# A change to a kernel

A Trainium2 kernel in raw Bass. Each change is traced through the code before it is run; then its result is given, and at the end why.

## The inputs

From the reference program:

~~~python
kernel_name = 'mk_audio_tower_d2_tok_audfeat512_r4_a16ca2'
~~~

The reference program's inputs, by name, type and shape:

~~~text
x: float32 [8, 64, 750]
L0_tok_weight: float32 [128, 64, 9]
L0_tok_bias: float32 [128]
L0_attn_delta_w: float32 [128, 128]
L0_attn_qkv_w: float32 [128, 128]
L0_attn_g1: float32 [16]
L0_attn_g2: float32 [16]
L0_attn_g3: float32 [16]
L0_ffn_Wg: float32 [128, 16]
L0_ffn_bg: float32 [16]
L0_ffn_We: float32 [16, 128, 128]
L0_ffn_be: float32 [16, 128]
L1_attn_Wq: float32 [128, 128]
L1_attn_Wk: float32 [128, 128]
L1_attn_Wv: float32 [128, 128]
L1_attn_Wb: float32 [128, 128]
L1_attn_Wo: float32 [128, 128]
L1_attn_ln_g: float32 [128]
L1_attn_ln_b: float32 [128]
L1_ffn_W_hash: float32 [4, 128]
L1_ffn_W1: float32 [64, 128, 512]
L1_ffn_b1: float32 [64, 512]
L1_ffn_W2: float32 [64, 512, 128]
L1_ffn_b2: float32 [64, 128]
~~~

## The kernel

This version passes the check below. Parts that the changes do not touch are left out, as marked.

~~~python
import numpy as np
import concourse.bass as bass
from concourse import mybir
from contextlib import ExitStack
FP32 = mybir.dt.float32
BF16 = mybir.dt.bfloat16
I32 = mybir.dt.int32
ALU = mybir.AluOpType
ACT = mybir.ActivationFunctionType
AX = mybir.AxisListType
B, CIN, L = 8, 64, 750
D, H, F = 128, 8, 16
TT, NT = 125, 6
NTILES = B * NT
HALF = L // 2
# ... lines 16 to 18 left out
G = 2
# ... lines 20 to 35 left out
    def sbuf(self, name, shape, dt=FP32):
        return self.stack.enter_context(self.nc.sbuf_tensor(f"{self.stage}_{name}", shape, dt))
# ... lines 38 to 40 left out
def convolution(nc, io, h, stats, psum, ident):
    with Memory(nc, "conv") as m:
# ... lines 43 to 52 left out
        with nc.Block() as block:
# ... lines 54 to 68 left out
            def _(pe):
                pe.wait_ge(loaded, 80)
                pe.wait_ge(padded, 4)
                with pe.Fori(0, B // 2) as i:
                    for u in range(2):
                        pe.wait_ge(conv_free, 2 * i + (u + 1))
                        for half in range(2):
                            for j in range(PAIRS):
                                rows = 128 if j < PAIRS - 1 else 64
                                mm = nc.tensor.matmul(
                                    psum[2 * u + half][:, 0:HALF], wconv[0:rows, j, :],
                                    xpad[0:rows, bass.ds(2 * i + u, 1), half * HALF + 2 * j:half * HALF + 2 * j + HALF],
                                    start=(j == 0), stop=(j == PAIRS - 1))
                        mm.then_inc(conv_ready, 1)
                    for u in range(2):
                        pe.wait_ge(hT_ready, 2 * (2 * i + u) + 2)
                        pe.wait_ge(turned_free, 2 * i + (u + 1))
                        for t in range(NT):
                            mm = nc.tensor.transpose(psum[4 + 2 * u + t // 3][0:TT, (t % 3) * D:(t % 3 + 1) * D],
                                                     hT[:, u, t * TT:(t + 1) * TT], ident[:])
                        mm.then_inc(turned_ready, 1)
            @block.scalar
            def _(act):
                act.sem_inc(conv_free, 2)
                with act.Fori(0, B // 2) as i:
                    for u in range(2):
                        act.wait_ge(conv_ready, 2 * i + (u + 1))
                        act.wait_ge(hT_free, 2 * i + (u + 1))
                        for half in range(2):
                            ins = nc.scalar.activation(hT[:, u, half * HALF:(half + 1) * HALF],
                                                       psum[2 * u + half][:, 0:HALF], ACT.Identity, bias=cbias[:])
# ... lines 100 to 123 left out
class Chain:
    def __init__(self, eng, sem, base=0, anchor=None):
        self.eng, self.sem, self.base, self.n, self.anchor = eng, sem, base, 0, anchor
    def add(self, ins):
        ins.then_inc(self.sem, 1)
        self.n += 1
    def settle(self):
        self.eng.wait_ge(self.sem, self.base + self.n)
        if self.anchor is not None:
            self.eng.sem_inc(self.anchor, 1)
    def link(self, ins):
        self.add(ins)
        self.settle()
def spread(scalars, n):
    rows, tiles = scalars.shape
    return scalars.unsqueeze(2).broadcast_to([rows, tiles, n])
# ... lines 140 to 148 left out
    chain.link(nc.vector.scalar_tensor_tensor(out=var, in0=tmp, scalar=0.25, in1=var, op0=ALU.mult, op1=ALU.add))
# ... lines 150 to 173 left out
def head_vectors(nc, io, h, mean, rstd, n3, dmax, pieces_dram, psum, ident, block_ones):
    with Memory(nc, "heads") as m:
# ... lines 176 to 202 left out
        def two_banks(bank):
            return [psum[bank][:, 0:HALF], psum[bank + 1][:, 0:HALF]]
        def split(eng, chain, source, rest, out, first):
            high, middle, low = (out[:, first + k, :] for k in range(PIECES))
# ... lines 207 to 210 left out
        with nc.Block() as block:
# ... lines 212 to 227 left out
            def _(pe):
                pe.wait_ge(setup, 1)
                with pe.Fori(0, B // 2) as i:
                    for u in range(2):
                        pe.wait_ge(xn_ready, 2 * i + (u + 1))
                        pe.wait_ge(dmax_ready, 2 * i + (u + 1))
                        for t in range(NT):
                            mm = nc.tensor.transpose(psum[4 * u + t // 3][:, (t % 3) * TT:(t % 3 + 1) * TT],
                                                     xn[0:TT, u, t, :], ident[0:TT, 0:TT])
                        mm.then_inc(xnT_psum, 1)
                    for u in range(2):
                        pe.wait_ge(xnT_ready, 2 * (2 * i + u) + 2)
                        pe.wait_ge(n3_ready, 2 * i + (u + 1))
                        for half in range(2):
                            mm = nc.tensor.matmul(psum[4 * u + 2 + half][:, 0:HALF], wT[:],
                                                  xnT[:, u, half * HALF:(half + 1) * HALF], start=True, stop=True)
                        mm.then_inc(w_psum, 1)
                    for u in range(2):
                        pe.wait_ge(sq_ready, 2 * (2 * i + u) + 2)
                        for half in range(2):
                            mm = nc.tensor.matmul(psum[4 * u + half][:, 0:HALF], block_ones[:],
                                                  sq[:, u, half * HALF:(half + 1) * HALF], start=True, stop=True)
                        mm.then_inc(ms_psum, 1)
                    for u in range(2):
                        pe.wait_ge(n_ready, 2 * i + (u + 1))
                        for t in range(NT):
                            mm = nc.tensor.transpose(psum[4 * u + 2 + t // 3][0:TT, (t % 3) * D:(t % 3 + 1) * D],
                                                     nT[:, u, t * TT:(t + 1) * TT], ident[:])
                        mm.then_inc(n3_psum, 1)
                        pe.wait_ge(n2_ready, 2 * i + (u + 1))
                        for half in range(2):
                            mm = nc.tensor.matmul(psum[4 * u + half][:, 0:HALF], bound_w[:],
                                                  sq[:, u, half * HALF:(half + 1) * HALF], start=True, stop=True)
                        mm.then_inc(bound_psum, 1)
            @block.scalar
            def _(act):
                act.wait_ge(setup, 1)
                with act.Fori(0, B // 2) as i:
                    for u in range(2):
                        act.wait_ge(xnT_psum, 2 * i + (u + 1))
                        for half in range(2):
                            nc.scalar.activation(xnT[:, u, half * HALF:(half + 1) * HALF],
                                                 psum[4 * u + half][:, 0:HALF], ACT.Identity).then_inc(xnT_ready, 1)
                    for u in range(2):
                        act.wait_ge(w_psum, 2 * i + (u + 1))
                        for half in range(2):
                            nc.scalar.activation(sq[:, u, half * HALF:(half + 1) * HALF],
                                                 psum[4 * u + 2 + half][:, 0:HALF], ACT.Square).then_inc(sq_ready, 1)
                    for u in range(2):
                        act.wait_ge(ms_psum, 2 * i + (u + 1))
                        for half in range(2):
                            nc.scalar.activation(rms[:, u, half * HALF:(half + 1) * HALF],
                                                 psum[4 * u + half][:, 0:HALF], ACT.Sqrt, bias=eps[:]).then_inc(rms_ready, 1)
# ... lines 281 to 292 left out
                        pool.sem_inc(nT_free, 1)
            @block.vector
            def _(dve):
                setup_chain = Chain(dve, dve_chain)
                dve.wait_ge(loaded, 64)
                dve.sem_inc(dmax_ready, 2)
                dve.sem_inc(n3_ready, 2)
                setup_chain.link(nc.vector.memset(eps[:], RMS_EPS))
                setup_chain.link(nc.vector.tensor_tensor(wT[:], wT[:], wTd[:], ALU.add))
                setup_chain.link(nc.vector.tensor_tensor(pcol[:], gcols[:, 0:1], gcols[:, 1:2], ALU.mult))
                setup_chain.link(nc.vector.tensor_scalar(pcol[:], pcol[:], F ** -0.5, None, ALU.mult))
                setup_chain.link(nc.vector.tensor_scalar(pabs[:], pcol[:], -1.0, None, ALU.mult))
                setup_chain.link(nc.vector.tensor_tensor(pabs[:], pabs[:], pcol[:], ALU.max))
                setup_chain.link(nc.vector.tensor_scalar(bound_w[:], block_ones[:], pabs[:], float(F), ALU.mult, ALU.mult))
                dve.sem_inc(setup, 1)
                with dve.Fori(0, B // 2) as i:
                    chain = Chain(dve, dve_chain, setup_chain.n + i * 24)
                    for u in range(2):
                        for t in range(NT):
                            col = (2 * i + u) * NT + t
                            chain.add(nc.vector.tensor_scalar(
                                xn[0:TT, u, t, :], h[0:TT, bass.ds(col, 1), :], mean[0:TT, bass.ds(col, 1)],
                                rstd[0:TT, bass.ds(col, 1)], ALU.subtract, ALU.mult))
                        chain.settle()
                        dve.sem_inc(xn_ready, 1)
                    for u in range(2):
                        dve.wait_ge(rms_ready, 2 * (2 * i + u) + 2)
                        chain.link(nc.vector.reciprocal(rms[:, u, :], rms[:, u, :]))
                        dve.wait_ge(nT_free, 2 * i + (u + 1))
                        for half in range(2):
                            cols = slice(half * HALF, (half + 1) * HALF)
                            ins = nc.vector.tensor_tensor(nT[:, u, cols], psum[4 * u + 2 + half][:, 0:HALF],
                                                          rms[:, u, cols], ALU.mult)
                            chain.add(ins)
                        chain.settle()
                        dve.sem_inc(n_ready, 1)
                        nc.vector.tensor_tensor(sq[:, u, :], nT[:, u, :], nT[:, u, :], ALU.mult).then_inc(n2_ready, 1)
                    for u in range(2):
                        dve.wait_ge(pieces_free, 2 * i + (u + 1))
                        split(nc.vector, chain, nT[:, u, :], rest[:, 0, u, :], pieces[:, u], 0).then_inc(a_split, 1)
                        dve.wait_ge(n3_psum, 2 * i + (u + 1))
                        for k in range(2):
                            ins = nc.vector.tensor_tensor(
                                n3[0:TT, bass.ds((2 * i + u) * NT + 3 * k, 3), :],
                                psum[4 * u + 2 + k][0:TT, 0:3 * D].rearrange("p (t d) -> p t d", d=D),
                                g3row[0:TT, :].unsqueeze(1).broadcast_to([TT, 3, D]), ALU.mult)
                        ins.then_inc(n3_ready, 1)
                        dve.wait_ge(bound_psum, 2 * i + (u + 1))
                        for half in range(2):
                            ins = nc.vector.tensor_reduce(dmax2[:, bass.ds(2 * (2 * i + u) + half, 1)],
                                                          psum[4 * u + half][:, 0:HALF], AX.X, ALU.max)
                        ins.then_inc(dmax_ready, 1)
                        dve.wait_ge(a_split, 2 * i + (u + 1))
                    assert chain.n == 24
                dve.wait_ge(dmax_ready, B + 2)
                nc.vector.tensor_reduce(dmax[:], dmax2[:].rearrange("p (b k) -> p b k", k=2), AX.X, ALU.max).then_inc(setup, 1)
def attention(nc, io, h, stats, n3, dmax, pieces_dram, psum_banks, psum, ident, ones):
    EBUFS = 3
    with Memory(nc, "att") as m:
        piece_a = m.sbuf("piece_a", [KROWS, G, 4, L], BF16)
        piece_b = m.sbuf("piece_b", [KROWS, G, 4, L], BF16)
        w2 = m.sbuf("w2", [128, G, D])
        w2d = m.sbuf("w2d", [128, G, D])
        head_start = m.sbuf("head_start", [128, H])
        dsel = m.sbuf("dsel", [128, B, H])
        guard = m.sbuf("guard", [128, B * H])
        e = m.sbuf("e", [128, EBUFS, 4, L])
        z = m.sbuf("z", [128, EBUFS, 4])
# ... lines 361 to 366 stand in the diff
        guard_psum = m.sem("guard_psum")
        ab_ready = [m.sem(f"ab_ready{g}") for g in range(G)]
        ab_free = [m.sem(f"ab_free{g}") for g in range(G)]
        att_ready, att_free, e_ready, e_free = (m.sem(s) for s in ("att_ready", "att_free", "e_ready", "e_free"))
        values_ready, scales_ready, scaleT_psum, scaleT_free = (
            m.sem(s) for s in ("values_ready", "scales_ready", "scaleT_psum", "scaleT_free"))
        y_psum, y_free, ys_ready, out_psum, out_free = (
            m.sem(s) for s in ("y_psum", "y_free", "ys_ready", "out_psum", "out_free"))
        dve_chain, dve_done = m.sem("dve_chain"), m.sem("dve_done")
# ... lines 376 to 381 stand in the diff
            with eng.Fori(1, B) as b:
                body(b, False)
        with nc.Block() as block:
            @block.sync
            def _(sp):
                sp.dma_start(w2[:], io["w_qkv_rows"]).then_inc(loaded, 16)
                sp.dma_start(w2d[:], io["w_delta_rows"]).then_inc(loaded, 16)
                sp.dma_start(head_start[:], io["head_start"]).then_inc(loaded, 16)
                with sp.Fori(0, B) as b:
                    for g in range(G):
                        sp.wait_ge(ab_free[g], b + 1)
                        for dst, which in ((piece_a, [0, 0, 1, 1, 0, 2]), (piece_b, [3, 4, 3, 4, 5, 3])):
                            for k, piece in enumerate(which):
                                src = pieces_dram[bass.ds(b, 1), piece, g * 64:(g + 1) * 64, :]
                                sp.dma_start(dst[k * F:(k + 1) * F, g, :, :],
                                             src.rearrange("o (q f) t -> f (o q) t", f=F)).then_inc(ab_ready[g], 16)
            @block.tensor
            def _(pe):
                pe.wait_ge(setup, 1)
                nc.tensor.matmul(psum[6][:, 0:B * H], ones[:], dsel[:].rearrange("p b h -> p (b h)"),
                                 start=True, stop=True).then_inc(guard_psum, 1)
                pe.sem_inc(ab_free[0], 1)
                pe.sem_inc(ab_free[1], 1)
                pe.wait_ge(setup, 2)
                def scores(b, s, q):
                    g, j = divmod(s, NT)
                    if j == 0 and q == 0:
                        pe.wait_ge(ab_ready[g], 192 * b + 192)
                    pe.wait_ge(att_free, 4 * SETS * b + (4 * s + q + 1))
                    for half in range(2):
                        mm = nc.tensor.matmul(psum[2 * (q % 2) + half][0:TT, 0:HALF],
                                              piece_a[:, g, q, j * TT:(j + 1) * TT],
                                              piece_b[:, g, q, half * HALF:(half + 1) * HALF], start=True, stop=True)
                    mm.then_inc(att_ready, 1)
                    if j == NT - 1 and q == 3:
                        pe.wait_ge(att_ready, 4 * SETS * b + (4 * s + q + 1))
                        pe.sem_inc(ab_free[g], 1)
                def weigh(b, s, k):
                    j = s % NT
                    half, lo, hi = CUTS[k]
                    if j == 0:
                        if k % 2 == 1:
                            lo = hi
                        else:
# ... lines 426 to 496 stand in the diff
                                e[0:TT, s % EBUFS, q, :].rearrange("p (a t) -> p a t", a=2),
                                psum_banks[0:TT, 2 * (q % 2):2 * (q % 2) + 2, 0:HALF], ACT.Exp,
                                bias=guard[0:TT, bass.ds(H * b + 4 * g + q, 1)],
                                accum_out=z[0:TT, s % EBUFS, q:q + 1]).then_inc(att_free, 1)
            @block.vector
            def _(dve):
                chain = Chain(dve, dve_chain)
                dve.wait_ge(loaded, 48)
                chain.link(nc.vector.memset(scales[:], 1.0))
                chain.link(nc.vector.tensor_tensor(w2[:], w2[:], w2d[:], ALU.add))
                chain.link(nc.vector.tensor_tensor(dsel[:], dmax[:].unsqueeze(2).broadcast_to([128, B, H]),
                                                   head_start[:].unsqueeze(1).broadcast_to([128, B, H]), ALU.mult))
# ... lines 509 to 515 stand in the diff
                    dve.wait_ge(scaleT_psum, G * b + (g + 1))
                    for half in range(2):
                        chain.add(nc.vector.tensor_copy(scaleT[:, half * HALF:(half + 1) * HALF],
# ... lines 519 to 531 stand in the diff
                    dve.wait_ge(out_psum, b + 1)
                    for k in range(2):
                        rows = h[0:TT, bass.ds(b * NT + 3 * k, 3), :]
                        chain.add(nc.vector.tensor_tensor(rows, rows, psum[6 + k][0:TT, 0:3 * D].rearrange(
                            "p (t d) -> p t d", d=D), ALU.add))
                    chain.settle()
                    dve.sem_inc(out_free, 1)
                def statistics(b, chain):
                    for t in range(NT):
                        chain.add(nc.vector.bn_stats(stats[0:TT, bass.ds(b * NT + t, 1), :],
                                                     h[0:TT, bass.ds(b * NT + t, 1), :]))
                    chain.settle()
                def weights(b, s, chain):
# ... lines 545 to 551 stand in the diff
                    z_inv = rz[0:TT, slot, :].unsqueeze(2).broadcast_to([TT, 4, F])
                    chain.link(nc.vector.tensor_tensor(values[0:TT, slot, :, 1, :], v, z_inv, ALU.mult))
                    dve.sem_inc(values_ready, 1)
                    chain.link(nc.vector.tensor_copy(scales[0:TT, g, j, :, 0, :], z_inv))
                    dve.sem_inc(scales_ready, 1)
                counted = []
# ... lines 558 to 575 stand in the diff
                    else:
                        assert chain.n == per_batch
                end_of_batch = 2 + 2 + 2 + NT
                per_batch = 4 * SETS + 4 + end_of_batch
                batches(dve, body)
# ... lines 581 to 587 stand in the diff
    for t in range(NT):
        col = batch * NT + t
        chain.add(nc.vector.tensor_scalar(
            xn[0:TT, t, :], h[0:TT, bass.ds(col, 1), :], mean[0:TT, bass.ds(col, 1)],
            rstd[0:TT, bass.ds(col, 1)], ALU.subtract, ALU.mult))
    chain.settle()
def expert_of_batch(nc, io, h, stats, mean, rstd, psum, ident, ones):
    NE = 16
    with Memory(nc, "expert_of_batch") as m:
        xn = m.sbuf("xn", [128, 2, NT, D])
        xnT = m.sbuf("xnT", [128, B, L])
        sums = m.sbuf("sums", [128, B, 2])
        wg = m.sbuf("wg", [128, NE])
        bg = m.sbuf("bg", [1, NE])
        scores = m.sbuf("scores", [1, B, NE])
        best = m.sbuf("best", [1, B])
        picks = m.sbuf("picks", [1, B, NE])
        countdown = m.sbuf("countdown", [1, NE])
        gate = m.sbuf("gate", [1, B])
        index = m.sbuf("index", [1, B], I32)
        gates = m.sbuf("gates", [128, B])
        w_sel = m.sbuf("w_sel", [128, B, D])
        b_sel = m.sbuf("b_sel", [1, B, D])
        w_gated = m.sbuf("w_gated", [128, 2, D])
        b_gated = m.sbuf("b_gated", [1, 2, D])
        xT = m.sbuf("xT", [128, 2, L])
        loaded, xn_ready, xnT_psum, xnT_ready, scores_psum = (
            m.sem(s) for s in ("loaded", "xn_ready", "xnT_psum", "xnT_ready", "scores_psum"))
        dve_chain, exp_in, exp_out, index_ready, picked, gates_psum = (
            m.sem(s) for s in ("dve_chain", "exp_in", "exp_out", "index_ready", "picked", "gates_psum"))
        gates_ready, gated_ready, xT_ready, xT_free, y_psum, y_free = (
            m.sem(s) for s in ("gates_ready", "gated_ready", "xT_ready", "xT_free", "y_psum", "y_free"))
        with nc.Block() as block:
            @block.sync
            def _(sp):
                sp.dma_start(wg[:], io["moe0_wg"]).then_inc(loaded, 16)
                sp.dma_start(bg[:], io["moe0_bg"]).then_inc(loaded, 16)
                sp.dma_start(countdown[:], io["countdown"]).then_inc(loaded, 16)
                sp.wait_ge(index_ready, 1)
                for b in range(B):
                    e = sp.value_load(index[0:1, b:b + 1], min_val=0, max_val=NE - 1)
                    sp.dma_start(w_sel[:, b, :], io["moe0_we"][bass.ds(e, 1), :, :].rearrange("o p n -> p (o n)")
                                 ).then_inc(picked, 16)
                    sp.dma_start(b_sel[:, b, :], io["moe0_be"][bass.ds(e, 1), :]).then_inc(picked, 16)
            @block.tensor
            def _(pe):
                with pe.Fori(0, B // 2) as i:
                    for u in range(2):
                        pe.wait_ge(xn_ready, 2 * i + (u + 1))
                        pe.wait_ge(xT_free, 2 * i + (u + 1))
                        for t in range(NT):
                            mm = nc.tensor.transpose(psum[2 * u + t // 3][:, (t % 3) * TT:(t % 3 + 1) * TT],
                                                     xn[0:TT, u, t, :], ident[0:TT, 0:TT])
                        mm.then_inc(xnT_psum, 1)
                pe.wait_ge(xnT_ready, 2 * B)
                pe.wait_ge(loaded, 48)
                for b in range(B):
                    for half in range(2):
                        mm = nc.tensor.matmul(psum[4][0:1, b * NE:(b + 1) * NE], sums[:, b, half:half + 1], wg[:],
                                              start=(half == 0), stop=(half == 1))
                mm.then_inc(scores_psum, 1)
                pe.wait_ge(gates_ready, 1)
                nc.tensor.matmul(psum[5][:, 0:B], ones[0:1, :], gate[:], start=True, stop=True).then_inc(gates_psum, 1)
                with pe.Fori(0, B // 2) as i:
                    for u in range(2):
                        pe.wait_ge(gated_ready, 2 * i + (u + 1))
                        pe.wait_ge(xT_ready, 2 * i + (u + 1))
                        pe.wait_ge(y_free, 2 * i + (u + 1))
# ... lines 656 to 660 left out
                        mm.then_inc(y_psum, 1)
            @block.scalar
            def _(act):
                act.sem_inc(xT_free, 2)
                with act.Fori(0, B // 2) as i:
                    for u in range(2):
                        act.wait_ge(xnT_psum, 2 * i + (u + 1))
                        for half in range(2):
                            nc.scalar.activation(
                                xnT[:, bass.ds(2 * i + u, 1), half * HALF:(half + 1) * HALF],
                                psum[2 * u + half][:, 0:HALF], ACT.Identity,
# ... lines 672 to 676 left out
                nc.scalar.activation(picks[:], scores[:], ACT.Exp).then_inc(exp_out, 1)
                with act.Fori(0, B // 2) as i:
                    for u in range(2):
                        act.wait_ge(y_free, 2 * i + (u + 1))
# ... lines 681 to 684 left out
            def _(dve):
# ... lines 686 to 712 left out
                dve.sem_inc(y_free, 2)
                after = NTILES + chain.n
                with dve.Fori(0, B // 2) as i:
                    chain = Chain(dve, dve_chain, after + 2 * (4 + NT) * i)
                    for u in range(2):
# ... lines 718 to 722 left out
                        chain.settle()
                        dve.sem_inc(gated_ready, 1)
                    for u in range(2):
                        dve.wait_ge(y_psum, 2 * i + (u + 1))
# ... lines 727 to 730 left out
                        chain.settle()
                        dve.sem_inc(y_free, 1)
# ... lines 733 to 735 left out
                        chain.settle()
                    assert chain.n == 2 * (4 + NT)
C = 10
SUB = C // 2
# ... lines 740 to 742 left out
def delta_projections(nc, io, h, mean, rstd, kq_all, v_all, beta, k_rows_dram, psum, ident):
    with Memory(nc, "proj") as m:
# ... lines 745 to 756 left out
        with nc.Block() as block:
# ... lines 758 to 771 left out
            def _(pe):
                pe.wait_ge(s["loaded"], 64)
                with pe.Fori(0, B) as b:
                    pe.wait_ge(s["xn_ready"], b + 1)
                    pe.wait_ge(s["kT_taken"], 2 * b + 2)
                    for t in range(NT):
                        mm = nc.tensor.transpose(psum[t // 3][:, (t % 3) * TT:(t % 3 + 1) * TT],
                                                 xn[0:TT, t, :], ident[0:TT, 0:TT])
# ... lines 780 to 792 left out
                    for which in range(2):
                        pe.wait_ge(s["v_taken" if which == 0 else "b_taken"], b + 1)
                        base = 5 if which == 0 else 0
                        for t in range(NT):
                            mm = nc.tensor.transpose(psum[base + t // 3][:, (t % 3) * TT:(t % 3 + 1) * TT],
                                                     kqn[0:TT, t, which * D:(which + 1) * D], ident[0:TT, 0:TT])
                        mm.then_inc(s["kT_psum"], 1)
            @block.scalar
            def _(act):
                act.sem_inc(s["kT_taken"], 2)
                with act.Fori(0, B) as b:
                    act.wait_ge(s["xnT_psum"], b + 1)
                    for half in range(2):
                        nc.scalar.activation(xnT[:, half * HALF:(half + 1) * HALF], psum[half][:, 0:HALF],
# ... lines 807 to 817 left out
                    for which in range(2):
                        act.wait_ge(s["kT_psum"], 2 * b + which + 1)
                        base = 5 if which == 0 else 0
                        for half in range(2):
                            nc.scalar.activation(turned[:, which, half * HALF:(half + 1) * HALF],
                                                 psum[base + half][:, 0:HALF], ACT.Identity).then_inc(s["kT_ready"], 1)
# ... lines 824 to 828 left out
            def _(dve):
                with dve.Fori(0, B) as b:
# ... lines 831 to 843 left out
                    chain.settle()
# ... lines 845 to 853 left out
                    chain.settle()
# ... lines 855 to 860 left out
                    chain.settle()
                    assert chain.n == 15
def triangular_coefficients(nc, kq_all, beta, coef_dram, psum, block_sum):
    with Memory(nc, "coef") as m:
# ... lines 865 to 881 left out
        with nc.Block() as block:
# ... lines 883 to 925 left out
            def _(dve):
                first = Chain(dve, s["dve_chain"])
                first.add(nc.vector.memset(inv[:], 0.0))
                first.add(nc.vector.memset(neg[:], 0.0))
                first.settle()
                for t in range(SUB):
                    first.add(nc.vector.memset(inv[:, :, :, t, t], 1.0))
                first.settle()
                dve.sem_inc(s["dots_free"], RING)
                def batch(b, base):
                    chain = Chain(dve, s["dve_chain"], base)
                    dve.wait_ge(s["cross_free"], b + 1)
                    for n, (d, width, lo, hi) in enumerate(groups):
# ... lines 939 to 952 left out
                        at = t0 * SUB + s0
                        dst = cross[:, lo:hi, at:at + (s1 - s0 - 1) * (SUB + 1) + 1:SUB + 1]
# ... lines 955 to 958 left out
                    chain.settle()
# ... lines 960 to 967 left out
                    chain.settle()
# ... lines 969 to 976 left out
                    for part in range(2):
                        beta_s = beta[:, bass.ds(b, 1), :].rearrange("p o (c t) -> p (o c) t", t=C)[:, :, part * SUB:(part + 1) * SUB]
                        at = 2 * SUB * SUB * part
                        chain.add(nc.vector.tensor_tensor(
                            out[:, :, at:at + SUB * SUB].rearrange("p c (t s) -> p c t s", s=SUB), inv[:, :, part],
                            beta_s.unsqueeze(2).broadcast_to([128, NCH, SUB, SUB]), ALU.mult))
                    chain.settle()
# ... lines 984 to 987 left out
                with dve.Fori(0, B) as b:
                    assert batch(b, first.n + per * b) == per
# ... lines 990 to 992 left out
def delta_rule(nc, io, kq_all, v_all, u_all, o_all, k_rows_dram, coef_dram, psum_banks, psum):
    with Memory(nc, "delta") as m:
# ... lines 995 to 1021 left out
        def own(x):
            return slice(x * BS, (x + 1) * BS)
# ... lines 1024 to 1030 left out
        with nc.Block() as block:
            @block.sync
            def _(sp):
                sp.dma_start(masks[:], io["pair_masks"]).then_inc(loaded, 16)
                def body(c, u, first, turn, half, uses):
# ... lines 1036 to 1046 left out
            def _(pool):
                def body(c, u, first, turn, half, uses):
# ... lines 1049 to 1051 left out
                    if not first:
# ... lines 1053 to 1062 left out
            def _(pe):
# ... lines 1064 to 1074 left out
                def residuals(c, u, x):
# ... lines 1076 to 1079 left out
                    for b in range(x * BS, (x + 1) * BS):
                        for w in range(4):
                            rows = slice(32 * w, 32 * w + 32)
# ... lines 1083 to 1085 left out
                def add_updates(c, u, x, turn):
# ... lines 1087 to 1089 left out
                    for b in range(x * BS, (x + 1) * BS):
                        for w in range(4):
                            rows = slice(32 * w, 32 * w + C)
# ... lines 1093 to 1099 left out
                def body(c, u, first, turn, half, uses):
                    residuals(c, u, 0)
                    if not first:
# ... lines 1103 to 1108 left out
            def _(act):
# ... lines 1110 to 1128 left out
                def body(c, u, first, turn, half, uses):
                    if not first:
# ... lines 1131 to 1136 left out
            def _(dve):
# ... lines 1138 to 1141 left out
                def body(c, u, first, turn, half, uses):
                    chain = Chain(dve, dve_chain, STREAMS * SOLVE * c + 1)
                    for x in range(STREAMS):
# ... lines 1145 to 1154 left out
                        def residual(out, lo, hi):
                            return nc.vector.tensor_tensor(
                                out, v_all[:, bass.ds(c, 1), b, lo:hi].rearrange("p o b t -> p (o b) t"),
                                psum[RING * x + u][:, 2 * C * BS * x:2 * C * BS * (x + 1)].rearrange(
                                    "p (b a) -> p b a", a=2 * C)[:, :, lo:hi], ALU.subtract)
                        chain.add(residual(r_x, 0, SUB))
                        chain.link(residual(terms[:, :, :, SUB], SUB, C))
# ... lines 1162 to 1174 left out
def within_chunks(nc, kq_all, u_all, o_all, psum, block_sum):
    BUFS = C // 2
    with Memory(nc, "within") as m:
# ... lines 1178 to 1189 left out
        with nc.Block() as block:
# ... lines 1191 to 1218 left out
            def _(dve):
                dve.sem_inc(s["dots_free"], BANKS)
                with dve.Fori(0, B) as b:
# ... lines 1222 to 1238 left out
                    chain.settle()
                    assert chain.n == 2 * len(groups)
def delta_output(nc, io, h, stats, mean, rstd, o_all, psum, ident, ones):
    with Memory(nc, "output") as m:
# ... lines 1243 to 1256 left out
        with nc.Block() as block:
# ... lines 1258 to 1262 left out
            def _(pe):
# ... lines 1264 to 1266 left out
                with pe.Fori(0, B // 2) as i:
                    for u in range(2):
                        pe.wait_ge(s["oT_ready"], 2 * i + (u + 1))
                        pe.wait_ge(s["o_free"], 2 * i + (u + 1))
                        for t in range(NT):
                            mm = nc.tensor.transpose(psum[2 * u + t // 3][0:TT, (t % 3) * D:(t % 3 + 1) * D],
                                                     oT[:, u, t * TT:(t + 1) * TT], ident[:])
# ... lines 1274 to 1302 left out
            def _(dve):
# ... lines 1304 to 1315 left out
                with dve.Fori(0, B // 2) as i:
                    chain = Chain(dve, s["dve_chain"], before + 2 * NT * i)
                    for u in range(2):
# ... lines 1319 to 1322 left out
                        chain.settle()
# ... lines 1324 to 1332 left out
                with dve.Fori(0, B // 2) as i:
                    chain = Chain(dve, s["dve_chain"], before + 2 * (1 + 2 * NT) * i)
                    for u in range(2):
# ... lines 1336 to 1344 left out
                        chain.settle()
# ... lines 1346 to 1349 left out
                        chain.settle()
# ... lines 1351 to 1356 left out
FCH = DFF // D
# ... lines 1358 to 1373 left out
def route(nc, io, h, mean, rstd, xn, weight, slot_in, slot_out, psum, ident, ones):
    with Memory(nc, "route") as m:
# ... lines 1376 to 1398 left out
        with nc.Block() as block:
# ... lines 1400 to 1405 left out
            def _(pe):
                pe.wait_ge(s["loaded"], 48)
                for g in range(NTILES // 3):
# ... lines 1409 to 1411 left out
                    for t in range(3):
                        mm = nc.tensor.transpose(psum[g % 2][:, t * TT:(t + 1) * TT], xn[0:TT, 3 * g + t, :],
                                                 ident[0:TT, 0:TT])
# ... lines 1415 to 1430 left out
                for k in range(NTILES // per_bank):
                    out = psum[k][0:TT, :].rearrange("p (t e) -> p t e", e=NEXP)
                    tiles = slice(k * per_bank, (k + 1) * per_bank)
                    nc.tensor.matmul(out, earlier16[0:TT, 0:TT], both[0:TT, tiles, :], start=True, stop=False)
                    pe.wait_ge(s["prior_ready"], 1)
                    mm = nc.tensor.matmul(out, ones16[0:TT, 0:TT], prior[0:TT, tiles, :], start=False, stop=True)
# ... lines 1437 to 1446 left out
            def _(dve):
# ... lines 1448 to 1469 left out
                chain.settle()
# ... lines 1471 to 1478 left out
                for a in range(ACTIVE):
                    for k in range(NTILES // per_bank):
                        tiles = slice(k * per_bank, (k + 1) * per_bank)
                        chain.add(nc.vector.tensor_tensor(
                            product[0:TT, tiles, :], psum[k][0:TT, :].rearrange("p (t e) -> p t e", e=NEXP),
                            hot[0:TT, a, tiles, :], ALU.mult))
                    chain.settle()
# ... lines 1486 to 1492 left out
                chain.settle()
# ... lines 1494 to 1514 left out
def experts(nc, io, slots_dram, y_dram, psum, ident):
    U = 4
    with Memory(nc, "experts") as m:
        w1 = m.sbuf("w1", [128, U, DFF])
        w2 = m.sbuf("w2", [128, U, FCH, D])
# ... lines 1520 to 1528 left out
        names = "turned_psum xT_ready inner_psum inner_ready y_psum y_ready y_free"
# ... lines 1530 to 1534 left out
        with nc.Block() as block:
            @block.sync
            def _(sp):
                sp.dma_start(b1[:], io["moe1_b1"]).then_inc(biases, 16)
                sp.dma_start(b2[:], io["moe1_b2"].partition_broadcast(128)).then_inc(biases, 16)
                def load(e, u):
                    sp.dma_start(x[0:HP, u], rows(slots_dram, e)).then_inc(got[u], 16)
                    sp.dma_start(w1[:, u, :], w1_of(e)).then_inc(got[u], 16)
                    sp.dma_start(w2[:, u], w2_of(e)).then_inc(got[u], 16)
                for u in range(U):
                    load(u, u)
                with sp.Fori(0, ROUNDS - 1) as i:
                    for u in range(U):
                        sp.wait_ge(s["y_psum"], U * i + (u + 1) + 2)
                        load(U * (i + 1) + u, u)
            @block.gpsimd
            def _(pool):
                with pool.Fori(0, ROUNDS) as i:
                    for u in range(U):
# ... lines 1554 to 1556 left out
                        pool.sem_inc(s["y_free"], 1)
            @block.tensor
            def _(pe):
                def first(i, u):
# ... lines 1561 to 1563 left out
                    for k in range(2):
                        mm = nc.tensor.transpose(psum[4 + u % 2][:, k * HP:(k + 1) * HP], x[0:HP, u, k, :],
                                                 ident[0:HP, 0:HP])
# ... lines 1567 to 1572 left out
                def second(i, u):
                    e = U * i + u
                    pe.wait_ge(s["y_ready"], e + 1)
                    for k in range(2):
                        for j in range(FCH):
                            pe.wait_ge(s["inner_ready"], FCH * e + (j + 1) + FCH)
                            mm = nc.tensor.matmul(psum[6 + u % 2][0:HP, k * D:(k + 1) * D],
                                                  inner[:, u % 2, j, k * HP:(k + 1) * HP], w2[:, u, j, :],
                                                  start=(j == 0), stop=(j == FCH - 1))
                    mm.then_inc(s["y_psum"], 1)
                first(0, 0)
                with pe.Fori(0, ROUNDS - 1) as i:
                    for u in range(U):
                        if u < U - 1:
                            first(i, u + 1)
                        else:
                            first(i + 1, 0)
                        second(i, u)
                for u in range(U):
                    if u < U - 1:
                        first(ROUNDS - 1, u + 1)
                    second(ROUNDS - 1, u)
            @block.scalar
            def _(act):
                act.sem_inc(s["inner_ready"], FCH)
                act.wait_ge(biases, 32)
                with act.Fori(0, ROUNDS) as i:
                    for u in range(U):
                        e = U * i + u
                        act.wait_ge(s["y_psum"], e + 1)
# ... lines 1603 to 1608 left out
            def _(dve):
# ... lines 1610 to 1612 left out
                dve.sem_inc(s["y_psum"], 2)
                dve.sem_inc(s["y_free"], U)
# ... lines 1615 to 1619 left out
                def biased(i, u):
                    e = U * i + u
                    dve.wait_ge(s["y_psum"], e + 1 + 2)
                    dve.wait_ge(s["y_free"], e + 1)
# ... lines 1624 to 1639 left out
def combine(nc, h, weight, slot_out, y_dram, out):
    R = 4
    with Memory(nc, "combine") as m:
# ... lines 1643 to 1646 left out
        with nc.Block() as block:
# ... lines 1648 to 1668 left out
            def _(sp):
                for g in range(NTILES // NT):
                    sp.wait_ge(used, NT * (g + 1))
                    tiles = slice(g * NT, (g + 1) * NT)
                    sp.dma_start(out_tiles[:, tiles, :], h[0:TT, tiles, :]).then_inc(stored, 16)
                sp.wait_ge(stored, 16 * (NTILES // NT))
def tower(nc, io, out):
# ... lines 1676 to 1680 left out
    with Memory(nc, "tower") as m:
# ... lines 1682 to 1685 left out
        ident = m.sbuf("ident", [128, 128])
        ones = m.sbuf("ones", [128, 128])
        banks = m.stack.enter_context(nc.psum_tensor("tower_banks", [128, 8, 512], FP32))
        psum = [banks[:, i, :] for i in range(8)]
        load_constants(nc, "constants", [(ident, io["ident"]), (ones, io["ones"])])
        zero_slots(nc, slots_dram)
        convolution(nc, io, h, stats, psum, ident)
        layernorm_scalars(nc, "ln1", stats, mean, rstd)
        with Memory(nc, "attention_values") as a:
# ... lines 1695 to 1698 left out
            head_vectors(nc, io, h, mean, rstd, n3, dmax, pieces_dram, psum, ident, block_ones)
            attention(nc, io, h, stats, n3, dmax, pieces_dram, banks, psum, ident, ones)
        layernorm_scalars(nc, "ln2", stats, mean, rstd)
        expert_of_batch(nc, io, h, stats, mean, rstd, psum, ident, ones)
        layernorm_scalars(nc, "ln3", stats, mean, rstd)
        with Memory(nc, "delta_values") as a:
# ... lines 1705 to 1708 left out
            with Memory(nc, "delta_rates") as r:
                beta = r.sbuf("beta", [128, B, L])
                delta_projections(nc, io, h, mean, rstd, kq_all, v_all, beta, k_rows_dram, psum, ident)
# ... lines 1712 to 1716 left out
            delta_output(nc, io, h, stats, mean, rstd, o_all, psum, ident, ones)
        layernorm_scalars(nc, "ln4", stats, mean, rstd)
        with Memory(nc, "routing") as a:
# ... lines 1720 to 1723 left out
            route(nc, io, h, mean, rstd, xn, weight, slot_in, slot_out, psum, ident, ones)
            dispatch(nc, xn, slot_in, slots_dram)
            experts(nc, io, slots_dram, y_dram, psum, ident)
# ... lines 1727 to 1736 left out
def kernel(**inputs):
# ... lines 1738 to 1741 left out
    def head_rows(w):
        return np.repeat(w.reshape(G, 4, 1, F, D), 2, axis=2).reshape(G, 128, D).transpose(1, 0, 2)
    taps = given["L0_tok_weight"].transpose(1, 2, 0)
    partition = np.arange(128)
    arrays = {
# ... lines 1747 to 1760 left out
        "ident": np.eye(128, dtype=f32), "ones": np.ones((128, 128), f32),
# ... lines 1762 to 1776 left out
~~~

## The check

Each version is built for the chip and then run in the instruction-level simulator with its race detector on. The run must end, and the outputs must be finite and agree with the reference within bounds. A version can fail by a data race, a semaphore race, a deadlock, NaN or inf, wrong values, a read of memory that it has not written, or a refusal by the build. The simulator fills memory that was never written with NaN and refuses most reads of bytes that still belong to an earlier tile.

## Change 1, to the kernel above

~~~diff
--- before.py
+++ after.py
@@ -361,6 +361,7 @@
         rz = m.sbuf("rz", [128, EBUFS, 4])
         values = m.sbuf("values", [128, EBUFS, 4, 2, F])
         scales = m.sbuf("scales", [128, G, NT, 4, 2, F])
+        first_exp = m.sbuf("first_exp", [1, 1])
         scaleT = m.sbuf("scaleT", [128, L])
         ys = m.sbuf("ys", [128, G, L])
         loaded, setup = m.sem("loaded"), m.sem("setup")
@@ -376,6 +377,7 @@
         gate = m.sem("gate")
         SETS = G * NT
         assert SETS % EBUFS == 0
+        LAG = 6
         CUTS = [(0, 0, 188), (0, 188, HALF), (1, 0, 188), (1, 188, HALF)]
         def batches(eng, body):
             body(0, True)
@@ -426,71 +428,74 @@
                             hi = HALF
                     if k == 0:
                         pe.wait_ge(values_ready, SETS * b + (s + 1))
-                        if j == 0:
-                            pe.wait_ge(y_free, G * b + (s // NT + 1))
+                    if k % 2 == 0 and j == 0:
+                        pe.wait_ge(y_free, 2 * G * b + (2 * (s // NT) + half + 1))
                     for q in range(4 if hi > lo else 0):
                         mm = nc.tensor.matmul(psum[4 + half][32 * q:32 * q + 32, lo:hi],
                                               values[0:TT, s % EBUFS, q, :, :].rearrange("p a f -> p (a f)"),
                                               e[0:TT, s % EBUFS, q, half * HALF + lo:half * HALF + hi],
                                               start=(j == 0), stop=(j == NT - 1), skip_group_check=True)
-                    if k == (3 if j > 0 else 2):
+                    if k % 2 == (1 if j > 0 else 0):
                         mm.then_inc(e_free, 1)
-                        if j == NT - 1:
-                            pe.wait_ge(e_free, SETS * b + (s + 1 + EBUFS))
-                            pe.sem_inc(y_psum, 1)
-                def turn_scales(b, g, tiles):
-                    if tiles[0] == 0:
-                        pe.wait_ge(scales_ready, SETS * b + (g + 1) * NT)
+                    if k % 2 == 1 and j == NT - 1:
+                        pe.wait_ge(e_free, 2 * (SETS * b + s + EBUFS) + half + 1)
+                        pe.sem_inc(y_psum, 1)
+                def turn_scales(b, g, t):
+                    pe.wait_ge(scales_ready, SETS * b + (g * NT + t + 1))
+                    if t == 0:
                         pe.wait_ge(out_free, (G + 1) * b + (g + 1))
-                    for t in tiles:
-                        mm = nc.tensor.transpose(psum[6 + t // 3][:, (t % 3) * TT:(t % 3 + 1) * TT],
-                                                 scales[0:TT, g, t, :, :, :].rearrange("p q a f -> p (q a f)"),
-                                                 ident[0:TT, 0:TT])
-                    if tiles[-1] == NT - 1:
+                    mm = nc.tensor.transpose(psum[6 + t // 3][:, (t % 3) * TT:(t % 3 + 1) * TT],
+                                             scales[0:TT, g, t, :, :, :].rearrange("p q a f -> p (q a f)"),
+                                             ident[0:TT, 0:TT])
+                    if t == NT - 1:
                         mm.then_inc(scaleT_psum, 1)
-                def project(b, t):
-                    if t == 0:
-                        pe.wait_ge(ys_ready, G * b + G)
+                def project(b, n):
+                    t, g = divmod(n, G)
+                    if n == 0:
+                        pe.wait_ge(ys_ready, 2 * G * b + 2 * G)
                         pe.wait_ge(out_free, (G + 1) * b + (G + 1))
-                    for g in range(G):
-                        mm = nc.tensor.matmul(psum[6 + t // 3][0:TT, (t % 3) * D:(t % 3 + 1) * D],
-                                              ys[:, g, t * TT:(t + 1) * TT], w2[:, g, :],
-                                              start=(g == 0), stop=(g == G - 1))
-                    if t == NT - 1:
+                    mm = nc.tensor.matmul(psum[6 + t // 3][0:TT, (t % 3) * D:(t % 3 + 1) * D],
+                                          ys[:, g, t * TT:(t + 1) * TT], w2[:, g, :],
+                                          start=(g == 0), stop=(g == G - 1))
+                    if n == G * NT - 1:
                         mm.then_inc(out_psum, 1)
                 def body(b, first):
                     for s in range(SETS):
                         for q in range(4):
                             scores(b, s, q)
-                            n = 4 * s + q - 5
+                            at = 4 * s + q + 1
+                            if 4 * NT <= at < 4 * NT + NT:
+                                turn_scales(b, 0, at - 4 * NT)
+                            if at == 4 * SETS:
+                                turn_scales(b, 1, 0)
+                            if at < NT and not first:
+                                turn_scales(b - 1, 1, at)
+                            n = 4 * s + q - LAG
                             if n >= 0:
                                 weigh(b, n // 4, n % 4)
                             elif not first:
                                 weigh(b - 1, SETS + n // 4, n % 4)
-                            if s % NT == 0 and q > 0:
-                                if s == NT:
-                                    turn_scales(b, 0, [2 * q - 2, 2 * q - 1])
-                                elif not first:
-                                    turn_scales(b - 1, 1, [2 * q - 2, 2 * q - 1])
-                            at = 4 * s + q - 9
-                            if 0 <= at < NT and not first:
+                            at = 4 * s + q - LAG - 4
+                            if 0 <= at < G * NT and not first:
                                 project(b - 1, at)
                 batches(pe, body)
-                for n in range(4 * SETS - 5, 4 * SETS):
+                for n in range(4 * SETS - LAG, 4 * SETS):
                     weigh(B - 1, n // 4, n % 4)
-                turn_scales(B - 1, 1, list(range(NT)))
-                for t in range(NT):
-                    project(B - 1, t)
+                for t in range(1, NT):
+                    turn_scales(B - 1, 1, t)
+                for n in range(G * NT):
+                    project(B - 1, n)
             @block.scalar
             def _(act):
                 act.wait_ge(setup, 2)
                 act.sem_inc(att_free, 2)
-                act.sem_inc(e_free, EBUFS)
+                act.sem_inc(e_free, 2 * EBUFS)
                 act.wait_ge(loaded, 48)
+                nc.scalar.activation(first_exp[:], guard[0:1, 0:1], ACT.Exp)
                 with act.Fori(0, B) as b:
                     for s in range(SETS):
                         g = s // NT
-                        act.wait_ge(e_free, SETS * b + (s + 1))
+                        act.wait_ge(e_free, 2 * (SETS * b + s) + 2)
                         for q in range(4):
                             pass_gate(act, att_ready, 4 * SETS * b + (4 * s + q + 1), gate)
                             nc.scalar.activation(
@@ -509,7 +514,7 @@
                 dve.sem_inc(setup, 1)
                 dve.wait_ge(guard_psum, 1)
                 chain.link(nc.vector.tensor_scalar(guard[:], psum[6][:, 0:B * H], -1.0, None, ALU.mult))
-                dve.sem_inc(y_free, 1)
+                dve.sem_inc(y_free, 2)
                 dve.sem_inc(out_free, 1)
                 dve.sem_inc(setup, 1)
                 def turned_scales(b, g, chain):
@@ -519,13 +524,11 @@
                                                         psum[6 + half][:, 0:HALF]))
                     chain.settle()
                     dve.sem_inc(out_free, 1)
-                def scaled(b, g, chain):
-                    dve.wait_ge(y_psum, G * b + (g + 1))
-                    for half in range(2):
-                        cols = slice(half * HALF, (half + 1) * HALF)
-                        chain.add(nc.vector.tensor_tensor(ys[:, g, cols], psum[4 + half][:, 0:HALF],
-                                                          scaleT[:, cols], ALU.mult))
-                    chain.settle()
+                def scaled(b, g, half, chain):
+                    dve.wait_ge(y_psum, 2 * (G * b + g) + half + 1)
+                    cols = slice(half * HALF, (half + 1) * HALF)
+                    chain.link(nc.vector.tensor_tensor(ys[:, g, cols], psum[4 + half][:, 0:HALF],
+                                                       scaleT[:, cols], ALU.mult))
                     dve.sem_inc(y_free, 1)
                     dve.sem_inc(ys_ready, 1)
                 def residual(b, chain):
@@ -545,7 +548,7 @@
                     g, j = divmod(s, NT)
                     dve.wait_ge(att_free, 4 * SETS * b + (4 * s + 4 + 2))
                     v = n3[0:TT, bass.ds(b * NT + j, 1), g * 64:(g + 1) * 64].rearrange("p o (q f) -> p (o q) f", f=F)
-                    dve.wait_ge(e_free, SETS * b + (s + 1))
+                    dve.wait_ge(e_free, 2 * (SETS * b + s) + 2)
                     slot = s % EBUFS
                     chain.add(nc.vector.tensor_copy(values[0:TT, slot, :, 0, :], v))
                     chain.link(nc.vector.reciprocal(rz[0:TT, slot, :], z[0:TT, slot, :]))
@@ -558,18 +561,16 @@
                 def body(b, first):
                     chain = Chain(dve, dve_done) if first else Chain(dve, dve_done, counted[0] + per_batch * (b - 1))
                     for s in range(SETS):
-                        if s == NT:
-                            turned_scales(b, 0, chain)
-                        if s == 0 and not first:
-                            turned_scales(b - 1, 1, chain)
+                        group_end = (b, 0) if s == NT else (b - 1, 1) if s == 0 and not first else None
+                        if group_end:
+                            turned_scales(*group_end, chain)
+                            scaled(*group_end, 0, chain)
+                        if s == 5 and not first:
+                            residual(b - 1, chain)
                         weights(b, s, chain)
-                        if s == NT:
-                            scaled(b, 0, chain)
-                        if s == 0 and not first:
-                            scaled(b - 1, 1, chain)
-                        if s == 3 and not first:
-                            residual(b - 1, chain)
-                        if s == 4 and not first:
+                        if group_end:
+                            scaled(*group_end, 1, chain)
+                        if s == 5 and not first:
                             statistics(b - 1, chain)
                     if first:
                         counted.append(chain.n)
@@ -581,7 +582,8 @@
                 assert counted[0] == per_batch - end_of_batch
                 chain = Chain(dve, dve_done, counted[0] + per_batch * (B - 1))
                 turned_scales(B - 1, 1, chain)
-                scaled(B - 1, 1, chain)
+                scaled(B - 1, 1, 0, chain)
+                scaled(B - 1, 1, 1, chain)
                 residual(B - 1, chain)
                 statistics(B - 1, chain)
 def normalized_tiles(nc, dve, chain, xn, h, mean, rstd, batch):
~~~

### Trace

1. Hunks in order.
   - New `first_exp` [1,1] SBUF tile.
   - `LAG = 6` replaces the literal 5.
   - `weigh`: `y_free`, `e_free` and `y_psum` now count halves (banks 4 and 5).
   - `turn_scales` does one tile per call; `project` does one (tile, group) per call, both in banks 6 and 7.
   - `body` and the PE tail: new slots for those calls.
   - ACT: `e_free` base 6, an extra Exp from `guard`, wait `2 * (SETS * b + s) + 2`.
   - DVE: `y_free` base 2, `scaled` per half, new wait in `weights`, `body` reordered, residual at s = 5, tail with two `scaled` calls.

2. The new Exp reads `guard[0:1, 0:1]`. Who writes it first? DVE runs `chain.link(nc.vector.tensor_scalar(guard[:], ...))`, whose settle waits for completion, then `dve.sem_inc(setup, 1)`. ACT stands behind `act.wait_ge(setup, 2)`. The input is a settled SBUF write. Default bias with Exp already occurs in `activation(picks[:], scores[:], ACT.Exp)`. Nobody reads `first_exp`. Its neighbours on ACT are a wait and the loop's Exps, which write other tiles. Growth is a few bytes, so no space sum is made; later fp32 tiles stay 4-byte aligned.

3. `e_free`. PE increments when `k % 2 == (1 if j > 0 else 0)`. For j > 0 that is k = 1 and 3. For j = 0 it is k = 0 and 2, where hi = HALF; odd k has lo = hi and issues no matmul. Two increments per set in either case. At s = 0, 1, 2 the waits are 2, 4, 6, met by the base of 6. At s = 3 the wait is 8, which is both halves of set 0, the last user of slot 0. At b = 7, s = 11 it is 192, which is 186 PE increments or 93 sets, ending at set 92; set 95 shares its slot (95 - 3 = 92). `e`, `z`, `values` and `rz` are guarded. Could PE's increments mix with ACT's initial six? PE's first matmul needs `values_ready`, which needs DVE's wait on `e_free` >= 2, hence ACT's increment. Ordered.

4. `y_psum`. For s = 5, k = 1, PE waits for 2*(5+3)+0+1 = 17, that is 6 + 10 + 1, its own latest matmul; at k = 3 it waits for 18. TensorE matmuls complete in program order, as the Trainium skill's TensorE page states, so the k = 0 matmuls are covered. Then DVE reads bank 4 at `y_psum` 1 while PE writes bank 5 in k = 2, 3. Different banks, so there is no collision.

5. `y_free`. Set 0 waits for 1 at k = 0 and 2 at k = 2; the base is 2. Set 6 waits for 3 and 4, given by `scaled(0,0,0)` and `scaled(0,0,1)`. Batch b, set 0 waits for 4b+1 and 4b+2; the two `scaled(b-1,1,*)` calls bring 2+4(b-1)+3 = 4b+1 and then 4b+2. Each bank is overwritten only after its read. `start=(j == 0)` spans the whole half per quadrant, so no partial clearing breaks a sum.

6. Tile schedule, idx = 4s+q. `at` 24..29 gives idx 23..28, g = 0 tiles 0..5. `at` 48 gives idx 47, g = 1 tile 0. In the next batch `at` 1..5 gives idx 0..4, tiles 1..5. The tail does 1..5. Every tile is issued exactly once. Each waits for `scales_ready` of its own set, incremented after `chain.link` of the scales copy.

7. Does releasing banks 6 and 7 still hold? `out_free` starts at 1 and gains three per batch: turned 0, turned 1, residual. `turn_scales(b,0,0)` needs 3b+1, after residual(b-1). `turn_scales(b,1,0)` needs 3b+2, after turned(b,0). `project(b,0)` needs 3b+3, after turned(b,1). In batch b+1 projects occupy idx 10..21, transposes idx 0..4, 23..28 and 47, with no overlap. Inside a tile, g = 0 starts and g = 1 stops with only banks 0 to 5 touched between, so the next tile's start clears bits of a finished tile only.

8. Is there a cycle at the group end? DVE at s = 6: turned_scales needs PE idx 28. PE reaches it needing exps through 26 (att_free 29 less base 2), which need set 3 weighed, n = 15 at idx 21. weigh(5,0) at idx 26 needs weights(5), already done. Tile 5 needs the same. `scaled` half 0 needs weigh(5,1), idx 27. weights(6) follows, then half 1 needs weigh(5,3), idx 29. PE idx 30 needs weights(6) and y_free 3; idx 32 needs y_free 4. Each lies behind work PE has already issued, so the chain moves on.

9. The same at a batch boundary: idx 0..5 weigh (10,2), (10,3), (11,0)..(11,3). turned_scales(b-1,1) needs idx 4, half 0 needs idx 3, half 1 needs idx 5. weigh(b,0,0) at idx 6 needs weights(b,0), which stands before half 1 on DVE and needs only set 9 weighed and set 0's exps. project at idx 10 needs `ys_ready` 4b, the completed half 1. Nothing returns to an unissued PE step.

10. Residual at s = 5 needs `out_psum` b, incremented at idx 21. PE before then needs at most weights(4), reached by weigh(4,0) at idx 22. At idx 23 PE needs the residual, which follows weights(4) on DVE. No cycle. General lag: the exp of idx i-2 needs weigh index at most i-11, while weigh has reached i-7 before idx i.

11. Buffer reuse. `ys[:, 0]` is rewritten at s = 6, after residual's `out_psum` wait at s = 5, so all projections have read it. `scaleT` is rewritten only after both settled `scaled` halves. `scales` of g = 1 is rewritten from s = 6, after the `scaleT_psum` wait at s = 0; g = 0 from s = 0 of the next batch, after the wait at s = 6. Statistics read `h` after residual settled.

12. Chain counts. First batch: 48 from weights, 2 turned, 2 scaled: 52. Later batches add 2+2+2+6 = 12, giving 64 = `per_batch`; 64-12 = 52 satisfies the assertion. The tail's base is 52+64*7, as `B - 1` gives. `ys_ready` gains 4 per batch, matching `2 * G * b + 2 * G`.

13. PE tail: weigh n = 42..47, then tiles 1..5, then 12 projections. DVE's final turned, two scaled, residual follow in the same order and all waits are supplied. `pass_gate` is left out and unchanged.

14. Weighing up: no fault was found. The riskiest new access is DVE's read of bank 4 while PE is still finishing the set in bank 5; it is closed by `pe.wait_ge(e_free, 2 * (SETS * b + s + EBUFS) + half + 1)` before `pe.sem_inc(y_psum, 1)`. The forecast is that the version passes.

Verdict before the run: it passes the check (chance of passing: 91 in 100).

### Result

The version passed the check.

## Why change 1 passed

A near version deadlocked:

~~~text
DeadlockException: Deadlock detected!
simulate(): machine quiescent with 7 timeline(s) still parked — deadlock:
  Core 0: PE waits for DVE, DVE waits for PE.
  The program has branches, so an instruction said to be still to come may never run.
  Core 0: PE is stuck at I-1525 (EventSemaphore, just before kernel.py:434): att_values_ready (Sem111) is 6 and must be >= 7. DVE I-2744 (EventSemaphore, just before kernel.py:556) would add 1, but comes 10 instructions after I-2728, where DVE is stuck; 17 more instructions would add to it.
[cut]
~~~

From that version to this one (the hunks that bear on the fault; 3 others are left out):

~~~diff
--- before.py
+++ after.py
@@ -464,4 +464,11 @@
                         for q in range(4):
                             scores(b, s, q)
+                            at = 4 * s + q + 1
+                            if 4 * NT <= at < 4 * NT + NT:
+                                turn_scales(b, 0, at - 4 * NT)
+                            if at == 4 * SETS:
+                                turn_scales(b, 1, 0)
+                            if at < NT and not first:
+                                turn_scales(b - 1, 1, at)
                             n = 4 * s + q - LAG
                             if n >= 0:
@@ -469,9 +476,4 @@
                             elif not first:
                                 weigh(b - 1, SETS + n // 4, n % 4)
-                            at = 4 * s + q - 1
-                            if 4 * NT <= at < 4 * NT + NT:
-                                turn_scales(b, 0, at - 4 * NT)
-                            if 0 <= at < NT and not first:
-                                turn_scales(b - 1, 1, at)
                             at = 4 * s + q - LAG - 4
                             if 0 <= at < G * NT and not first:
~~~

The tightest place is DVE at the group end. `turned_scales(*group_end, chain)` stands before `weights(b, s, chain)`, so DVE waits for all six transposes of group 0 before it supplies the seventh `values_ready`. PE must therefore issue tile 5 before `weigh(b, 6, 0)`.

`at = 4 * s + q + 1`, placed before the `weigh` calls, does this. Tile 5 (`at` 29) is issued at loop index 28, and `weigh(b, 6, 0)` (n = 24) comes at index 30.

The near version had `at = 4 * s + q - 1` after the `weigh` calls. Tile 5 then fell at index 30, behind `weigh(b, 6, 0)` in the same trip. PE stopped at `pe.wait_ge(values_ready, SETS * b + (s + 1))`. The message shows this: `att_values_ready` is 6 and must be >= 7, and DVE I-2744 would add 1 but comes 10 instructions after I-2728, where DVE is stuck. The message does not name DVE's wait. It is likely `scaleT_psum` in `turned_scales(b, 0, chain)`.

The batch boundary had the same cycle (not run): tile 5 of group 1 at index 6, behind `weigh(b, 0, 0)`. Now it is at index 4. The rule comes from the code: two in-order streams must not each wait for a later instruction of the other.

On a chip. No chip run of this version is shown, and a pass in the simulator leaves that open.

The trace in hindsight. Step 8 decided it: it put the last transpose at idx 28 and `weights(6)`'s first use at idx 30. Step 9 did the same at the batch boundary, idx 4 against idx 6.

Step 10 is false where it says "PE before then needs at most weights(4), reached by weigh(4,0) at idx 22". Index 22 lies after `out_psum` at index 21. Up to there `weigh` reaches n = 15, so PE needs only `weights(3)`, first at index 18. The conclusion stands.

Step 14 ranked the read of bank 4 as riskiest, while the near version broke at the order that step 8 had traced. Step 13 left `pass_gate` unread. The pass settles that doubt for the simulator only.

To carry over. When transposes or matmuls are spread over the trips of a software-pipelined loop, find the trip of the last one and check that it is issued before the first PE wait whose increment the consuming engine makes only after taking the whole group. Repeat this at the batch boundary.
